# A change to a kernel

A Trainium2 kernel in raw Bass. Each change is traced through the code before it is run; then its result is given, and at the end why.

## The inputs

The reference program's inputs, by name, type and shape:

~~~text
x: float32 [12500, 128]
src: int32 [212500]
dst: int32 [212500]
edge_type_16: int32 [212500]
L0_gnn_weight: float32 [8, 128, 128]
L0_gnn_w_comp: float32 [16, 8]
L0_gnn_h_bias: float32 [128]
L1_gnn_W_neigh: float32 [128, 128]
L1_gnn_W_self: float32 [128, 128]
L1_gnn_b_self: float32 [128]
~~~

## The kernel

This version passes the check below. Parts that the changes do not touch are left out, as marked.

~~~python
import concourse.bass as bass
from concourse import mybir
from contextlib import ExitStack
import math
F32 = mybir.dt.float32
I32 = mybir.dt.int32
ALU = mybir.AluOpType
ACT = mybir.ActivationFunctionType
AX = mybir.AxisListType.X
BF16 = mybir.dt.bfloat16
DVE_ONLY = [mybir.EngineType.DVE]
P = 128
WIN = 16
CPG = 8
UNROLL = 8
SLOTS = 8
AHEAD = 8
WIDE_SLOTS = 4
TPH = 4
QUAD = TPH * P
SHIFT = 3 * QUAD
PLAIN = 24
# ... lines 23 to 28 left out
def gnn_kernel(nc, x_in, src, dst, etype, weight, w_comp, h_bias, w_neigh, w_self, b_self, x1_rows, out):
# ... lines 30 to 37 left out
    etiles = -(-n_edges // (P * P))
    chunks = etiles * P
    groups = chunks // CPG
# ... lines 41 to 50 left out
    nodes_p = tiles_p * P
    full_rows = ntiles * P
# ... lines 53 to 56 left out
    HALF = UNROLL // 2
# ... lines 58 to 70 left out
    for q in range(units):
        g0 = (plain_units + q) * UNROLL
# ... lines 73 to 77 left out
    def piece(q, h):
        g0 = (plain_units + q) * UNROLL
        before = sum(late_of(g) for g in range(g0, g0 + h))
        after = before + late_of(g0 + h)
# ... lines 82 to 85 left out
    with ctx:
        def sb(name, shape, dt=F32):
            return ctx.enter_context(nc.sbuf_tensor(name, shape, dt))
        def pb(name, shape):
            return ctx.enter_context(nc.psum_tensor(name, shape, F32))
        def sem(name):
            return ctx.enter_context(nc.semaphore(name))
        acc = sb("acc", [P, 2, nodes_p])
        mem = acc[:, :, :].rearrange("p k n -> p (k n)")
# ... lines 95 to 101 left out
        src_t = sb("src_t", [P, chunks + SLOTS * CPG], I32)
        rel_t = sb("rel_t", [P, chunks])
        base = sb("base", [1, chunks], I32)
        span = sb("span", [1, 2], I32)
        ident = sb("ident", [P, P])
        onesm = sb("onesm", [P, P])
        lane_i = sb("lane_i", [P, P], I32)
# ... lines 109 to 111 left out
        zeros_b = sb("zeros_b", [P, TPH, widest], BF16)
# ... lines 113 to 115 left out
        count_i = sb("count_i", [P, etiles + groups], I32)
        count_v = sb("count_v", [P, etiles + groups], I32)
        thr = sb("thr", [P, etiles + groups])
        padding = sb("padding", [P, etiles])
        expected = sb("expected", [P, etiles])
        lates = sb("lates", [P, etiles])
        lates8 = sb("lates8", [P, etiles])
        verdict = sb("verdict", [P, 8])
# ... lines 124 to 129 stand in the diff
        rel_l = sb("rel_l", [P, late_cols - PLAIN * CPG + CPG])
        base_l = sb("base_l", [1, late_cols - PLAIN * CPG + CPG], I32)
        late_b = sb("late_b", [P, UNROLL * CPG], BF16)
# ... lines 133 to 135 left out
        dst_1 = sb("dst_1", [P, UNROLL * CPG], I32)
        parts_i = sb("parts_i", [P, TPH, UNROLL * CPG], I32)
        deg_cols = sb("deg_cols", [P, ntiles])
        pos_i = sb("pos_i", [P, UNROLL * CPG], I32)
        place_i = sb("place_i", [P, 2, UNROLL * CPG], I32)
# ... lines 141 to 146 left out
        part_i = sb("part_i", [P, 1], I32)
# ... lines 148 to 150 left out
        bias_col = sb("bias_col", [P, 1])
# ... lines 152 to 166 left out
        zero = sb("zero", [P, 1])
# ... lines 168 to 173 left out
        work0 = first_layer(chunks).rearrange("p (t e) -> p t e", t=etiles)
# ... lines 175 to 194 left out
        src_i = sums[:, 0:chunks].rearrange("p (t e) -> p t e", t=etiles).bitcast(I32)
        dst_i = halves[:, 0:chunks].rearrange("p (t e) -> p t e", t=etiles).bitcast(I32)
        lo_and_end = stats[:, 0, :, :].rearrange("p a b -> p (a b)")[:, 0:etiles + 1]
        lo = lo_and_end[:, 0:etiles]
        flat = steps[:, :].rearrange("p (t e) -> p t e", t=etiles)
# ... lines 200 to 207 left out
        checks = ybank[0].rearrange("p (k e) -> p k e", k=TPH)
        next_lo = ybank[1][:, 0:etiles]
        tps = [pb(f"tps{i}", [P, TPH, P]) for i in range(2)]
# ... lines 211 to 213 left out
        lbank = [z[:, 0] for z in zbanks]
# ... lines 215 to 263 left out
        s_relc = sem("s_relc")
        s_set = sem("s_set")
        s_pad = sem("s_pad")
        s_ids = sem("s_ids")
# ... lines 268 to 270 left out
        s_bias = sem("s_bias")
# ... lines 272 to 274 left out
        s_srcf = sem("s_srcf")
        s_relf = sem("s_relf")
        s_lo = sem("s_lo")
        s_tr = sem("s_tr")
        s_trc = sem("s_trc")
        s_rowp = sem("s_rowp")
# ... lines 281 to 291 stand in the diff
            @block.sync
            def _(sp):
                sp.dma_start(src_i[:, 0, :], src[0:P * P].rearrange("(p e) -> p e", e=P)).then_inc(s_first, 16)
                sp.wait_ge(s_pad, 2)
                for dram, tile, t0 in ((dst, dst_i, 0), (src, src_i, 1)):
                    sp.dma_start(tile[:, t0:etiles - 1, :],
                                 dram[t0 * P * P:(etiles - 1) * P * P].rearrange("(t p e) -> p t e", p=P, e=P)).then_inc(s_ids, 16)
                    sp.dma_start(tile[0:last_tile_chunks, etiles - 1, :],
                                 dram[(etiles - 1) * P * P:full_chunks * P].rearrange("(p e) -> p e", e=P)).then_inc(s_ids, 16)
                    sp.dma_start(tile[last_tile_chunks:last_tile_chunks + 1, etiles - 1, 0:rest_edges],
                                 dram[full_chunks * P:n_edges].rearrange("(p e) -> p e", p=1)).then_inc(s_ids, 16)
                    if tile is dst_i:
                        sp.dma_start(bias_col[:, :], h_bias.rearrange("(p o) -> p o", o=1)).then_inc(s_bias, 16)
                sp.dma_start(wb, weight.rearrange("b i o -> i b o")).then_inc(s_w, 16)
                sp.dma_start(wn[:, :], w_neigh).then_inc(s_w, 16)
                sp.dma_start(ws[:, :], w_self).then_inc(s_w, 16)
                sp.dma_start(bself[:, :], b_self.rearrange("(p o) -> p o", p=1).to_broadcast([P, d])).then_inc(s_w, 16)
# ... lines 309 to 314 stand in the diff
                nc.gpsimd.iota(part_i[:, :], pattern=[[0, 1]], base=0, channel_multiplier=1).then_inc(s_const, 1)
                nc.gpsimd.iota(count_i[:, 0:etiles], pattern=[[P, etiles]], base=0, channel_multiplier=1).then_inc(s_const, 1)
                nc.gpsimd.iota(count_i[:, etiles:etiles + groups], pattern=[[1, groups]], base=0,
                               channel_multiplier=0).then_inc(s_const, 1)
                nc.gpsimd.memset(ident[:, :], 0.0).then_inc(s_pl, 1)
                pool.wait_ge(s_pl, 1)
                nc.gpsimd.affine_select(out=ident[:, :], in_=ident[:, :], compare_op=ALU.not_equal, fill=1.0, base=0,
                                        pattern=[[-1, P]], channel_multiplier=1).then_inc(s_const, 1)
                nc.gpsimd.memset(wc_blk[:, :, :], 0.0).then_inc(s_blk0, 1)
                nc.gpsimd.memset(src_t[:, chunks:chunks + SLOTS * CPG], 0).then_inc(s_const, 1)
# ... lines 325 to 330 left out
            @block.scalar
            def _(act):
                act.wait_ge(s_first, 16)
# ... lines 334 to 359 stand in the diff
                nc.vector.memset(src_i[:, etiles - 1, :], 0).then_inc(s_pad, 1)
                nc.vector.memset(zero[:, :], 0.0).then_inc(s_pad, 1)
                nc.vector.memset(onesm[:, :], 1.0)
# ... lines 363 to 366 left out
                nc.vector.memset(lo_and_end[:, etiles:etiles + 1], float(n_nodes))
# ... lines 368 to 373 left out
                nc.vector.tensor_scalar(padding[:, :], count_i[:, 0:etiles], float(full_chunks), None,
                                        ALU.is_ge).then_inc(s_dl, 1)
# ... lines 376 to 379 left out
                nc.vector.tensor_scalar(part_f[:, 1:2], part_f[:, 0:1], float(P // 2), None, ALU.is_ge).then_inc(s_dl, 1)
# ... lines 381 to 383 left out
                nc.vector.tensor_scalar(tri64[:, :], lanes[:, :], part_f[:, 0:1], None, ALU.is_ge).then_inc(s_dl, 1)
                dve.wait_ge(s_dl, 7)
                nc.vector.tensor_scalar(count_v[:, :], count_i[:, :], 2.0, -2.0 - 2.0 * BEHIND, ALU.mult,
                                        ALU.add).then_inc(s_dl, 1)
                nc.vector.tensor_scalar(xt[:, 0, :], lanes[:, :], float(P // 2), part_f[:, 1:2], ALU.is_ge,
                                        ALU.is_equal).then_inc(s_dl, 1)
                nc.vector.tensor_scalar(due[:, :], count_i[:, 0:etiles], QUAD / 8.5, -QUAD / 8.5, ALU.mult, ALU.add).then_inc(s_dl, 1)
                dve.wait_ge(s_dl, 10)
                nc.vector.tensor_scalar(count_v[:, :], count_v[:, :], 0.0, 3856.0, ALU.max, ALU.mult).then_inc(s_dl, 1)
                nc.vector.tensor_tensor(tri64[:, :], tri64[:, :], xt[:, 0, :], ALU.mult).then_inc(s_dl, 1)
# ... lines 394 to 396 left out
                nc.vector.tensor_scalar(thr[:, :], count_v[:, :], float(FRONT), float(QUAD), ALU.min,
                                        ALU.mult).then_inc(s_dl, 1)
                dve.wait_ge(s_dl, 14)
                nc.vector.scalar_tensor_tensor(out=thr[:, :], in0=count_i[:, :], scalar=float(PLAIN), in1=thr[:, :],
                                               op0=ALU.is_ge, op1=ALU.mult).then_inc(s_dl, 1)
                dve.wait_ge(s_dl, 15)
                nc.vector.tensor_scalar(expected[:, :], thr[:, 0:etiles], -early_share * P, P * 16.0 / 17.0, ALU.mult,
                                        ALU.add).then_inc(s_dl, 1)
                dve.wait_ge(s_ids, 96)
                nc.vector.tensor_reduce(lo, dst_i, AX, ALU.min).then_inc(s_dl, 1)
                nc.vector.tensor_scalar(work1, dst_i, float(n_nodes), None, ALU.min).then_inc(s_dl, 1)
                dve.wait_ge(s_dl, 18)
                nc.vector.tensor_scalar(lo, lo, float(n_nodes), None, ALU.min).then_inc(s_lo, 1)
# ... lines 410 to 413 left out
                nc.vector.tensor_tensor(apart, work0, thr[:, 0:etiles].unsqueeze(2).to_broadcast([P, etiles, P]),
                                        ALU.is_ge).then_inc(s_dl, 1)
                nc.vector.scalar_tensor_tensor(out=xt[:, 0, :], in0=work1[:, etiles - 1, :], scalar=float(n_nodes),
                                               in1=work1[:, etiles - 1, :], op0=ALU.is_lt, op1=ALU.mult).then_inc(s_dl, 1)
                nc.vector.tensor_reduce(hi[:, 0:etiles - 1], work1[:, 0:etiles - 1, :], AX, ALU.max).then_inc(s_dl, 1)
                nc.vector.tensor_tensor(flat[:, :, 0:P - 1], work1[:, :, 1:P], work1[:, :, 0:P - 1],
                                        ALU.subtract).then_inc(s_order, 1)
                dve.wait_ge(s_next, 1)
                nc.vector.tensor_tensor(flat[:, :, P - 1], next_lo, work1[:, :, P - 1], ALU.subtract).then_inc(s_order, 1)
                dve.wait_ge(s_dl, 21)
                nc.vector.tensor_reduce(lates[:, :], apart, AX, ALU.add).then_inc(s_dl, 1)
                nc.vector.tensor_reduce(hi[:, etiles - 1:etiles], xt[:, 0, :], AX, ALU.max).then_inc(s_dl, 1)
                dve.wait_ge(s_order, 2)
                nc.vector.tensor_reduce(loop_n[:, :], flat, AX, ALU.add).then_inc(s_order, 1)
                dve.wait_ge(s_dl, 23)
                dve.wait_ge(s_order, 3)
                nc.vector.tensor_tensor(lates[:, :], lates[:, :], loop_n[:, :], ALU.subtract).then_inc(s_order, 1)
                dve.wait_ge(s_order, 4)
                nc.vector.scalar_tensor_tensor(out=lates8[:, :], in0=padding[:, :], scalar=float(P), in1=lates[:, :],
                                               op0=ALU.mult, op1=ALU.add).then_inc(s_dl, 1)
                dve.wait_ge(s_dl, 24)
                nc.vector.scalar_tensor_tensor(out=lates[:, :], in0=padding[:, :], scalar=20.0, in1=lates[:, :],
                                               op0=ALU.mult, op1=ALU.add).then_inc(s_dl, 1)
# ... lines 437 to 439 left out
                nc.vector.tensor_tensor(apart, work0, work1, ALU.not_equal).then_inc(s_dl, 1)
                nc.vector.tensor_tensor(expected[:, :], hi, due[:, :], ALU.subtract).then_inc(s_dl, 1)
                nc.vector.tensor_tensor(due[:, :], due[:, :], lo, ALU.subtract).then_inc(s_dl, 1)
                nc.vector.tensor_tensor(padding[:, :], hi, lo, ALU.subtract).then_inc(s_dl, 1)
# ... lines 444 to 448 left out
                nc.vector.tensor_tensor(apart, apart, flat, ALU.mult).then_inc(s_order, 1)
                nc.vector.tensor_reduce(orders[:, 3:4], steps[:, :], AX, ALU.min).then_inc(s_order, 1)
                dve.wait_ge(s_order, 6)
                nc.vector.tensor_reduce(orders[:, 4:5], apart.rearrange("p t e -> p (t e)"), AX, ALU.max).then_inc(s_order, 1)
                dve.wait_ge(s_dl, 32)
                nc.vector.tensor_scalar(orders[:, 0:1], orders[:, 0:1], -1.0, None, ALU.add).then_inc(s_order, 1)
                nc.vector.tensor_scalar(orders[:, 3:4], orders[:, 3:4], -1.0, None, ALU.mult).then_inc(s_order, 1)
                nc.vector.tensor_scalar(orders[:, 2:3], verdict[:, 3:4], -float(SHIFT - WIN - 2 * QUAD), None,
                                        ALU.add).then_inc(s_dl, 1)
                dve.wait_ge(s_dl, 33)
                dve.wait_ge(s_order, 9)
                nc.vector.tensor_reduce(late[:, 0:1], orders[:, :], AX, ALU.max).then_inc(s_dl, 1)
                dve.wait_ge(s_dl, 34)
                nc.vector.tensor_tensor(late[0:1, 0:1], late[0:1, 0:1], lo[0:1, 0:1], ALU.max).then_inc(s_order, 1)
                for k, (q, m) in enumerate(quads):
                    dve.wait_ge(s_trr, k + 1)
                    nc.vector.tensor_copy(rel_t[:, q * P:(q + m) * P].rearrange("p (t e) -> p t e", t=m),
                                          tps[1][:, 0:m, :]).then_inc(s_relc, 1)
                dve.wait_ge(s_chk, 1)
# ... lines 468 to 473 stand in the diff
                wide_by = xout.rearrange("p s t f -> p (s t f)")[0:etiles, 0:8 * P].rearrange("p (s h c) -> p s h c", s=8, h=2)
                short_of = xin.rearrange("p s t f -> p (s t f)")[0:etiles, 0:8 * P].rearrange("p (s h c) -> p s h c", s=8, h=2)
                nc.vector.memset(wide_by, -FAR).then_inc(s_dl, 1)
# ... lines 477 to 494 left out
                for s in range(1, 9):
                    n = UNROLL * CPG - s
                    last = nc.vector.scalar_tensor_tensor(out=wide_by[:, s - 1, :, 0:n], in0=wide_by[:, s - 1, :, 0:n],
                                                          scalar=float(2 - REACH - P), in1=short_of[:, s - 1, :, 0:n],
                                                          op0=ALU.add, op1=ALU.min)
# ... lines 500 to 503 left out
                nc.vector.tensor_scalar(verdict[0:etiles, 4:5], verdict[0:etiles, 4:5], -float(DRIFT), None,
                                        ALU.add).then_inc(s_dl, 1)
                nc.vector.tensor_scalar(verdict[0:etiles, 5:6], verdict[0:etiles, 5:6], -1.0, -float(DRIFT), ALU.mult,
                                        ALU.add).then_inc(s_dl, 1)
                nc.vector.tensor_scalar(verdict[0:etiles, 6:7], verdict[0:etiles, 6:7], float(P), None,
                                        ALU.add).then_inc(s_dl, 1)
                dve.wait_ge(s_dl, 45)
                nc.vector.tensor_scalar(verdict[0:etiles, 7:8], verdict[0:etiles, 7:8], float(P - 1), None,
                                        ALU.add).then_inc(s_dl, 1)
                dve.wait_ge(s_dl, 49)
                nc.vector.tensor_reduce(late[0:etiles, 1:2], verdict[0:etiles, 3:8], AX, ALU.max).then_inc(s_dl, 1)
                dve.wait_ge(s_dl, 50)
# ... lines 516 to 527 stand in the diff
                nc.vector.tensor_scalar(flags[0:1, 2:3], flags[0:1, 0:1], float(WIN), None, ALU.is_lt).then_inc(s_dl, 1)
                dve.wait_ge(s_dl, 53)
                nc.vector.scalar_tensor_tensor(out=span[0:1, 1:2], in0=flags[0:1, 1:2], scalar=0.0,
                                               in1=flags[0:1, 2:3], op0=ALU.is_le, op1=ALU.mult).then_inc(s_dl, 1)
                dve.wait_ge(s_dl, 54)
                dve.wait_ge(s_w, 16 * (4 + CPG))
                dve.wait_ge(s_bias, 16)
            @block.tensor
            def _(pe):
                pe.wait_ge(s_const, 5)
                pe.wait_ge(s_firstf, 1)
                nc.tensor.transpose(tps[0][:, 0, :], work3, ident[:, :]).then_inc(s_firstt, 1)
                pe.wait_ge(w1.idx_ready, SLOTS)
                pe.wait_ge(s_relf, 1)
                pe.wait_ge(s_srcf, 1)
                for k, (q, m) in enumerate(quads):
                    if k:
                        pe.wait_ge(s_relc, k)
                    for j in range(m):
                        last = nc.tensor.transpose(tps[1][:, j, :], work2[:, q + j, :], ident[:, :])
                    last.then_inc(s_trr, 1)
                    if k == 0:
                        for j in range(m):
                            last = nc.tensor.transpose(tps[0][:, j, :], work0[:, q + j, :], ident[:, :])
                        last.then_inc(s_tr, 1)
                    if k == 0:
                        nc.tensor.matmul(next_lo, next_chunk, lo, start=True, stop=False)
                        nc.tensor.matmul(next_lo, next_tile, lo_and_end[:, 1:etiles + 1], start=False,
                                         stop=True).then_inc(s_next, 1)
                pe.wait_ge(s_tot, 1)
                nc.tensor.matmul(checks[0:etiles, 0, :], lates[:, :], tri64[:, :], start=True, stop=True)
# ... lines 559 to 572 stand in the diff
                for k, (q, m) in enumerate(quads):
                    if k:
                        pe.wait_ge(s_trc, k)
# ... lines 576 to 589 stand in the diff
        in_order = nc.values_load(span[0:1, 1:2], min_val=0, max_val=1,
                                  skip_runtime_bounds_check_because="a comparison's result")
        def gather_groups(pool, w, table, first=0):
            def body(i, us):
                for u in us:
                    s = u % SLOTS
                    pool.wait_ge(w.idx_ready, i * UNROLL + u + 1)
                    pool.sem_inc(w.turn, 1)
# ... lines 598 to 609 left out
        def forget_gathers(pool, w):
            for s in range(SLOTS):
                pool.wait_ge(w.gathered[s], groups // SLOTS * 16 * CPG)
            pool.dma_reset(range(w.gathered[0].num, w.gathered[-1].num + 1))
        def stage_first_indices(w):
            for s in range(SLOTS):
                nc.scalar.copy(idx[:, s, :], src_t[:, s * CPG:(s + 1) * CPG]).then_inc(w.idx_ready, 1)
        def stage_indices(w, i, u):
            nc.scalar.copy(idx[:, u % SLOTS, :],
                           src_t[:, bass.ds((i * UNROLL + u + SLOTS) * CPG, CPG)]).then_inc(w.idx_ready, 1)
# ... lines 620 to 625 left out
        def add_group(dve, w, i, u, ready, kinds):
# ... lines 627 to 631 left out
            for c in range(CPG):
# ... lines 633 to 635 left out
                add = nc.vector.tensor_tensor(target, target, yps[u % 2][:, 0:kinds, c, :], ALU.add)
                add.then_inc(w.rmw if c < CPG - 1 else w.group_added, 1)
        def next_sweep(dve, w):
            nc.vector.tensor_scalar(lane[:, :], lane[:, :], float(WIN), None, ALU.add).then_inc(w.moved, 1)
# ... lines 640 to 642 left out
        def load_relations_by_body(sp, w):
            def relations(i, h, count):
                for q in range(count):
                    g0 = (i * UNROLL + h * HALF + q) * group_edges
# ... lines 647 to 650 left out
            def last_half():
                e0 = full_chunks * P
                part = last_group_chunks * n_rels
# ... lines 654 to 658 left out
                g0 = last_group * group_edges
# ... lines 660 to 809 left out
        def normalise(act, n, k, s=0, m=TPH):
            act.wait_ge(n.factors, k + 1)
            act.sem_inc(n.step_a, 1)
# ... lines 813 to 826 left out
        with nc.If(in_order):
            rows_read = sem("rows_read")
            marked = sem("marked")
            late_seen = sem("late_seen")
# ... lines 831 to 850 left out
            late_parts = [y.rearrange("p (v k) -> p v k", v=TPH) for y in ybank]
# ... lines 852 to 855 left out
            lanes_p = tps[0][:, 0, :]
            parts_p = tps[0][:, 1:3, :].rearrange("p a b -> p (a b)").rearrange("p (v k) -> p v k", v=TPH)
            bself_p = tps[0][:, 3, :]
            table_step = 9 * P
            table_parts = 16 * (4 * -(-full_rows // table_step) + 2)
            all_quads = last_quad + 1
            staged_at = {done_at(k) + 1: k for k in range(all_quads)}
# ... lines 863 to 877 stand in the diff
                    engine.wait_ge(semaphore, count)
            def tiles_of(k):
                return last_tiles if k == last_quad else TPH
            def stores(k):
                return (k // 2) * 48 + (80 if k == last_quad else 48)
            def narrow(g):
                return g < PLAIN
# ... lines 885 to 912 left out
            with nc.Block() as block:
                @block.sync
                def _(sp):
                    def relations(m, q):
                        g = m * HALF + q
                        i, h = divmod(m, 2)
                        if g < last_group:
                            sp.dma_start(erep[:, h, q, :],
                                         etype[g * group_edges:(g + 1) * group_edges].rearrange("(c e) -> c e", c=CPG)
                                         .unsqueeze(1).to_broadcast([CPG, n_rels, P])).then_inc(w1.relations_in[h], 16)
                            return
                        e0 = full_chunks * P
                        part = last_group_chunks * n_rels
# ... lines 926 to 1054 left out
                def _(act):
# ... lines 1056 to 1064 left out
                    def stage_quad(k):
                        act.wait_ge(w1.group_added, done_at(k))
                        after(act, n1.product, k)
                        nc.scalar.copy(stage[:, 0:tiles_of(k)], mem[:, SHIFT + k * QUAD:SHIFT + k * QUAD + tiles_of(k) * P]
                                       ).then_inc(n1.staged, 1)
                    def clear_quad(k):
                        n0 = k * QUAD
                        act.wait_ge(n1.product, k + 1)
                        nc.scalar.copy(mem[:, SHIFT + n0:SHIFT + n0 + QUAD],
                                       zero[:, 0:1].to_broadcast([P, QUAD])).then_inc(n1.zeroed, 1)
                        act.wait_ge(stored1[k % 2], stores(k))
                        nc.scalar.copy(mem[:, 2 * SHIFT + n0:2 * SHIFT + n0 + QUAD],
                                       bias_col[:, 0:1].to_broadcast([P, QUAD])).then_inc(n1.zeroed, 1)
                    for g in range(groups + 6):
                        if g < groups:
# ... lines 1080 to 1085 stand in the diff
                            roots_of(n1, out_at[g])
                            normalise_quad(n1, out_at[g])
                        if g in cleared_at:
                            clear_quad(cleared_at[g])
                    for k in range(all_quads):
                        m = tiles_of(k)
                        act.wait_ge(n2.turned, k + 1)
                        after(act, n2.product, k)
                        nc.scalar.copy(xt[:, 0:m, :], tps[1][:, 0:m, :]).then_inc(n2.xt_ready, 1)
# ... lines 1095 to 1097 left out
                def _(dve):
                    def add_windows(n, k, base_n, sums):
# ... lines 1100 to 1102 left out
                        nc.vector.tensor_tensor(xout[:, k % 2, 0:m], xin[:, k % 2, 0:m], sums[:, 0:m, :],
                                                ALU.add).then_inc(n.added, 1)
# ... lines 1105 to 1115 left out
                    def quad_factors(n, k):
# ... lines 1117 to 1120 left out
                        nc.vector.scalar_tensor_tensor(out=shift[:, :], in0=mv[:, :, 0], scalar=-1.0, in1=rstd[:, :],
                                                       op0=ALU.mult, op1=ALU.mult).then_inc(n.factors, 1)
# ... lines 1123 to 1136 left out
                    def quad_means(k):
# ... lines 1138 to 1141 left out
                        nc.vector.tensor_tensor(xin[:, k % 2, 0:m], xin[:, k % 2, 0:m],
                                                bself_p.unsqueeze(1).to_broadcast([P, m, d]), ALU.add).then_inc(n2.rdeg, 1)
# ... lines 1144 to 1146 left out
                        nc.vector.tensor_tensor(own, own, tps[1][:, 0:m, :].rearrange("p t e -> p (t e)"),
                                                ALU.add).then_inc(n2.deg, 1)
                        dve.wait_ge(n2.deg, k + 1)
                        nc.vector.tensor_tensor(stage[:, 0:m].rearrange("p t e -> p (t e)"),
                                                mem[:, k * QUAD:k * QUAD + m * P], rdeg[:, k % 2, 0:m * P],
                                                ALU.mult).then_inc(n2.staged, 1)
# ... lines 1153 to 1158 left out
                    def scale(g):
                        m = g // HALF
                        after(dve, rows_read, g - 3)
                        nc.vector.tensor_tensor(
                            oh1[:, g % 4], rel_t[:, g * CPG:(g + 1) * CPG].unsqueeze(2).to_broadcast([P, CPG, WIN]),
                            lane[:, :].unsqueeze(1).to_broadcast([P, CPG, WIN]), ALU.is_equal).then_inc(w1.onehot, 1)
                        after(dve, w1.z_done, g - 3)
                        dve.wait_ge(w1.wc_ready, m + 1)
                        dve.wait_ge(w1.onehot, g + 1)
                        nc.vector.tensor_tensor(
                            a[:, g % 4], oh1[:, g % 4].unsqueeze(2).to_broadcast([P, CPG, n_bases, WIN]),
                            wcp[:, m % 2, g % HALF, :].rearrange("p (c b) -> p c b", c=CPG).unsqueeze(3)
                            .to_broadcast([P, CPG, n_bases, WIN]), ALU.mult).then_inc(w1.a_ready, 1)
                    def add_sums(g):
                        first = 1 if narrow(g) else 0
                        _, starts = nc.values_load_multi_w_load_instructions(
                            base[0:1, g * CPG:(g + 1) * CPG], engines=DVE_ONLY, min_val=0, max_val=n_nodes,
                            skip_runtime_bounds_check_because="clamped to the number of nodes, and acc is padded")
                        dve.wait_ge(w1.y_done, g + 1)
                        after(dve, w1.group_added, g)
                        for c in range(CPG):
                            target = kinds3[:, first:3, bass.ds(starts[c], WIN)]
                            if c:
# ... lines 1182 to 1209 stand in the diff
                        if g + 2 < groups:
# ... lines 1211 to 1216 stand in the diff
                    nc.vector.tensor_copy(lanes_p, lanes[:, :]).then_inc(ruled, 1)
                    nc.vector.scalar_tensor_tensor(out=rel_t[:, 0:PLAIN * CPG], in0=loops_b[:, 0:PLAIN * CPG],
                                                   scalar=float(4 * WIN), in1=rel_t[:, 0:PLAIN * CPG], op0=ALU.mult,
                                                   op1=ALU.add).then_inc(ruled, 1)
# ... lines 1221 to 1226 left out
                    def late_onehot(j):
                        if j < PLAIN:
# ... lines 1229 to 1231 left out
                        else:
                            c0 = (j - PLAIN) * CPG
# ... lines 1234 to 1243 left out
                    def add_late(j):
# ... lines 1245 to 1253 left out
                        for c in range(real):
# ... lines 1255 to 1257 left out
                            add = nc.vector.tensor_tensor(target, target, late_sums[j % 4][:, c, 0:wide_by], ALU.add)
                            add.then_inc(w2.rmw if c < real - 1 else w2.group_added, 1)
                    done = 0
                    def mark_late(q):
                        c0 = (plain_units + q) * unit_cols
                        nc.vector.scalar_tensor_tensor(out=late_b[:, :], in0=src_t[:, c0:c0 + unit_cols],
                                                       scalar=float(full_rows), in1=loops_b[:, c0:c0 + unit_cols],
                                                       op0=ALU.is_ge, op1=ALU.subtract).then_inc(step, 1)
                        nc.vector.tensor_copy(base_f[0:1, :], base[0:1, c0:c0 + unit_cols]).then_inc(bases_kept, 1)
                        dve.wait_ge(step, 8 * q + 1)
                        nc.vector.tensor_scalar(away[:, :], late_b[:, :], -float(P * P), float(P * P), ALU.mult,
                                                ALU.add).then_inc(step, 1)
                    def keep_totals(q):
                        c0 = (plain_units + q) * unit_cols
# ... lines 1272 to 1383 left out
                def _(pe):
                    def rows_arrived(n, g):
                        pe.wait_ge(n.gathered[g % SLOTS], (g // SLOTS + 1) * 16 * CPG)
                    def bank_free(kind, which):
# ... lines 1388 to 1393 stand in the diff
                        bank_free("quad", k)
                        pe.wait_ge(n1.staged, k + 1)
# ... lines 1396 to 1401 stand in the diff
                        for q in range(HALF):
                            last = nc.tensor.matmul(wcp[:, m % 2, q, :], eoh[:, m % 2, q, :],
                                                    wc_blk[:, :, :].rearrange("p c b -> p (c b)"), start=True, stop=True)
                        last.then_inc(w1.wc_ready, 1)
                    def sum_group(g):
                        after(pe, w1.z_copied, g - 1)
# ... lines 1408 to 1412 left out
                    def early_sums(g):
                        bank_free("group", g)
# ... lines 1415 to 1427 left out
                    for g in range(groups + 4):
                        if g % HALF == 2 and g // HALF + 1 < 2 * bodies:
                            scale_by_relation(g // HALF + 1)
                        if g < groups:
                            sum_group(g)
                        if 1 <= g <= groups:
                            project_group(g - 1)
                        if g < groups:
# ... lines 1436 to 1441 stand in the diff
                        nc.tensor.matmul(own_base[q % 2], onesm[0:1, :], base_f[0:1, :], start=True, stop=True).then_inc(totalled, 1)
                    def rank_late(q):
                        pe.wait_ge(totals_kept, q + 1)
# ... lines 1445 to 1447 left out
                    def pack_group(q, h):
# ... lines 1449 to 1454 left out
                        values = carried[:, t % UNROLL, 0:CPG * TPH * many].rearrange("p (c v k) -> p c v k", c=CPG, v=TPH)
# ... lines 1456 to 1720 left out
~~~

## The check

Each version is built for the chip and then run in the instruction-level simulator with its race detector on. The run must end, and the outputs must be finite and agree with the reference within bounds. A version can fail by a data race, a semaphore race, a deadlock, NaN or inf, wrong values, a read of memory that it has not written, or a refusal by the build. The simulator fills memory that was never written with NaN and refuses most reads of bytes that still belong to an earlier tile. The race detector takes semaphore waits and drains, with what follows from them, as order. Queue order serves between TensorE's matmuls and transposes, except in the row-tile case below; on another engine it does not order a compute instruction's write after an earlier compute instruction's read, whatever the distance. It also counts as data races, when nothing orders them, two engines on one PSUM bank and 32-partition quadrant, reads included; two matmuls from different row tiles of one tiling mode into one bank and quadrant; and two Pool instructions in which different Q7 cores both read or both write the same 16 partitions, the cores being counted from each operand's start partition. A wait on an engine's compute instruction covers its earlier compute instructions. Most reads of SBUF or PSUM bytes last written under another tensor's name are refused, padding included.

## Change 1, to the kernel above

~~~diff
--- before.py
+++ after.py
@@ -124,6 +124,7 @@
         steps = sb("steps", [P, etiles * P])
         part_f = sb("part_f", [P, 2])
         loops_b = sb("loops_b", [P, chunks], BF16)
+        base_rows = sb("base_rows", [etiles, P], I32)
         loop_n = sb("loop_n", [P, etiles])
         orders = sb("orders", [P, 5])
         idx_l = sb("idx_l", [P, late_cols - PLAIN * CPG + CPG], I32)
@@ -281,11 +282,14 @@
         s_tot = sem("s_tot")
         s_chk = sem("s_chk")
         s_next = sem("s_next")
+        s_base = sem("s_base")
+        s_based = sem("s_based")
         s_order = sem("s_order")
         s_loops = sem("s_loops")
         s_loopc = sem("s_loopc")
         table_in = sem("table_in")
         table = nc.dram_tensor("x_x1_rows", (2 * full_rows, 2 * d), F32, kind="Internal").ap()
+        base_dram = nc.dram_tensor("chunk_bases", (etiles, P), I32, kind="Internal").ap()
         deg_rows = nc.dram_tensor("deg_rows", (1, nodes_p), F32, kind="Internal").ap()
         quads = [(q, min(TPH, etiles - q)) for q in range(0, etiles, TPH)]
         with nc.Block() as block:
@@ -309,6 +313,12 @@
                 sp.wait_ge(s_blk0, 1)
                 for c in range(CPG):
                     sp.dma_start(wc_blk[c * n_rels:(c + 1) * n_rels, c, :], w_comp).then_inc(s_w, 16)
+                sp.wait_ge(s_base, 1)
+                sp.dma_start(base_dram, base_rows[:, :]).then_inc(s_based, 16)
+                sp.wait_ge(s_based, 16)
+                sp.dma_start(base[0:1, 0:chunks], base_dram.rearrange("t e -> (t e)").rearrange("(o k) -> o k", o=1)
+                             ).then_inc(s_based, 16)
+                sp.wait_ge(s_based, 32)
             @block.gpsimd
             def _(pool):
                 nc.gpsimd.iota(lane_i[:, :], pattern=[[1, P]], base=0, channel_multiplier=0).then_inc(s_const, 1)
@@ -334,26 +344,23 @@
                 nc.scalar.copy(work3, src_i[:, 0, :]).then_inc(s_firstf, 1)
                 act.wait_ge(s_firstt, 1)
                 nc.scalar.copy(idx[:, :, :].rearrange("p s c -> p (s c)"), tps[0][:, 0, 0:SLOTS * CPG]).then_inc(w1.idx_ready, SLOTS)
-                act.wait_ge(s_ids, 96)
-                nc.scalar.copy(work0, src_i).then_inc(s_srcf, 1)
-                act.wait_ge(s_bias, 16)
-                parts = [(0, SHIFT, zero), (SHIFT, 2 * SHIFT, bias_col), (2 * SHIFT, nodes_p // 2, zero),
-                         (nodes_p // 2, nodes_p, zero)]
-                assert len(parts) == len(quads)
+                parts = [(0, SHIFT, zero), (2 * SHIFT, nodes_p // 2, zero), (nodes_p // 2, nodes_p, zero),
+                         (SHIFT, 2 * SHIFT, bias_col)]
                 act.wait_ge(s_pad, 3)
+                for k, (b0, b1, fill) in enumerate(parts):
+                    if k == len(parts) - 1:
+                        act.wait_ge(s_ids, 96)
+                        nc.scalar.copy(work0, src_i).then_inc(s_srcf, 1)
+                        act.wait_ge(s_bias, 16)
+                    nc.scalar.copy(acc[:, 0, b0:b1], fill[:, 0:1].to_broadcast([P, b1 - b0])).then_inc(s_set, 1)
                 for k, (q, m) in enumerate(quads):
                     act.wait_ge(s_tr, k + 1)
                     nc.scalar.copy(src_t[:, q * P:(q + m) * P], tps[0][:, 0:m, :]).then_inc(s_trc, 1)
-                    b0, b1, fill = parts[k]
-                    nc.scalar.copy(acc[:, 0, b0:b1], fill[:, 0:1].to_broadcast([P, b1 - b0])).then_inc(s_set, 1)
-                for k, (q, m) in enumerate(quads):
-                    act.wait_ge(s_loops, k + 1)
-                    nc.scalar.copy(loops_b[:, q * P:(q + m) * P], tps[1][:, 0:m, :]).then_inc(s_loopc, 1)
                 act.wait_ge(s_dl, 1)
                 nc.scalar.activation(std[:, 0:1], onesm[:, 0:1], ACT.Sqrt).then_inc(s_al, 1)
                 act.wait_ge(s_al, 1)
-                act.wait_ge(s_set, len(quads))
-                act.wait_ge(s_loopc, len(quads))
+                act.wait_ge(s_set, len(parts))
+                act.wait_ge(s_trc, len(quads))
             @block.vector
             def _(dve):
                 nc.vector.memset(dst_i[:, etiles - 1, :], int(FAR)).then_inc(s_pad, 1)
@@ -468,6 +475,7 @@
                 seen = scratch[0:etiles, 2 * P:6 * P].rearrange("p (k e) -> p k e", k=TPH)
                 units_in = seen.rearrange("p k (h c) -> p k h c", h=2)
                 nc.vector.tensor_copy(seen, checks[0:etiles, :, :]).then_inc(s_dl, 1)
+                nc.vector.tensor_copy(base_rows[:, :], checks[0:etiles, 2, :]).then_inc(s_base, 1)
                 dve.wait_ge(s_dl, 35)
                 span8 = scratch[0:etiles, 0:P - 16].rearrange("p (h c) -> p h c", h=2)
                 gap1 = scratch[0:etiles, 6 * P:7 * P - 1]
@@ -516,12 +524,7 @@
                 dve.wait_ge(s_order, 10)
                 nc.vector.tensor_tensor(late[0:etiles, 0:1], late[0:etiles, 0:1], late[0:etiles, 1:2],
                                         ALU.max).then_inc(s_lo, 1)
-                for k, (q, m) in enumerate(quads):
-                    dve.wait_ge(s_rowp, k + 1)
-                    nc.vector.tensor_copy(base[0:1, q * P:(q + m) * P].rearrange("p (t e) -> p t e", t=m),
-                                          lbank[k % 2][0:1, 0:m, :]).then_inc(s_relc, 1)
-                dve.wait_ge(s_relc, 2 * len(quads))
-                dve.wait_ge(s_rowp, len(quads) + 1)
+                dve.wait_ge(s_rowp, 1)
                 nc.vector.tensor_reduce(flags[0:1, 0:2], lbank[0][0:1, 0:2, :], AX, ALU.max).then_inc(s_dl, 1)
                 dve.wait_ge(s_dl, 51)
                 nc.vector.tensor_copy(span[0:1, 0:1], flags[0:1, 0:1]).then_inc(s_dl, 1)
@@ -559,14 +562,6 @@
                 nc.tensor.matmul(checks[0:etiles, 1, :], lates8[:, :], tri64[:, :], start=True, stop=True)
                 nc.tensor.matmul(checks[0:etiles, 2, :], lo, ident[:, :], start=True, stop=True)
                 nc.tensor.matmul(checks[0:etiles, 3, :], hi, ident[:, :], start=True, stop=True).then_inc(s_chk, 1)
-                for k, (q, m) in enumerate(quads):
-                    if k >= 2:
-                        pe.wait_ge(s_relc, len(quads) + k - 1)
-                    for j in range(m):
-                        last = nc.tensor.matmul(lbank[k % 2][0:1, j, :], lo[:, q + j:q + j + 1], ident[:, :],
-                                                start=True, stop=True)
-                    last.then_inc(s_rowp, 1)
-                pe.wait_ge(s_relc, 2 * len(quads) - 1)
                 pe.wait_ge(s_lo, 3)
                 nc.tensor.matmul(lbank[0][0:1, 0, :], wide, ident[:, :], start=True, stop=True)
                 nc.tensor.matmul(lbank[0][0:1, 1, :], late[:, 0:1], ident[:, :], start=True, stop=True).then_inc(s_rowp, 1)
@@ -576,14 +571,6 @@
                         for j in range(m):
                             last = nc.tensor.transpose(tps[0][:, j, :], work0[:, q + j, :], ident[:, :])
                         last.then_inc(s_tr, 1)
-                pe.wait_ge(s_order, 2)
-                pe.wait_ge(s_relc, len(quads))
-                for k, (q, m) in enumerate(quads):
-                    if k:
-                        pe.wait_ge(s_loopc, k)
-                    for j in range(m):
-                        last = nc.tensor.transpose(tps[1][:, j, :], flat[:, q + j, :], ident[:, :])
-                    last.then_inc(s_loops, 1)
         nc.all_engine_barrier()
         span_v = nc.values_load(span[0:1, 0:1], min_val=0, max_val=n_nodes - 1,
                                 skip_runtime_bounds_check_because="a difference of two node numbers")
@@ -863,15 +850,18 @@
             turned_at = {done_at(k) + 2: k for k in range(all_quads)}
             out_at = {done_at(k) + 3: k for k in range(all_quads)}
             cleared_at = {done_at(k) + 5: k for k in range(all_quads)}
+            loops_at = {2 + 2 * k: k for k in range(len(quads))}
             banks = [ybank[0], ybank[1], tps[1][:, :, :].rearrange("p t e -> p (t e)")]
             users = []
             bank_of, held_by = {}, {}
             for g in range(groups + 6):
-                for use in ([("group", g)] if g < groups else []) + ([("quad", turned_at[g])] if g in turned_at else []):
+                for use in (([("group", g)] if g < groups else []) + ([("quad", turned_at[g])] if g in turned_at else [])
+                            + ([("loops", loops_at[g])] if g in loops_at else [])):
                     bank_of[use] = len(users) % len(banks)
                     held_by[use] = users[len(users) - len(banks)] if len(users) >= len(banks) else None
                     users.append(use)
             windows = {g: banks[bank_of["group", g]].rearrange("p (k c n) -> p k c n", k=4, c=CPG) for g in range(groups)}
+            loops_in = {k: banks[bank_of["loops", k]].rearrange("p (t e) -> p t e", t=TPH) for k in range(len(quads))}
             turned = {k: banks[bank_of["quad", k]].rearrange("p (t e) -> p t e", t=TPH) for k in range(all_quads)}
             def after(engine, semaphore, count):
                 if count > 0:
@@ -1080,6 +1070,10 @@
                             act.wait_ge(w1.z_done, g + 1)
                             after(act, w1.y_done, g - 1)
                             nc.scalar.copy(zsb[:, g % 2], zps[g % 2][:, :, :, :]).then_inc(w1.z_copied, 1)
+                        if g in loops_at:
+                            q, m = quads[loops_at[g]]
+                            act.wait_ge(s_loops, loops_at[g] + 1)
+                            nc.scalar.copy(loops_b[:, q * P:(q + m) * P], loops_in[loops_at[g]][:, 0:m, :]).then_inc(s_loopc, 1)
                         if g in staged_at:
                             stage_quad(staged_at[g])
                         if g in out_at:
@@ -1182,28 +1176,30 @@
                                 dve.wait_ge(w1.rmw, g * (CPG - 1) + c)
                             add = nc.vector.tensor_tensor(target, target, windows[g][:, first:3, c, :], ALU.add)
                             add.then_inc(w1.rmw if c < CPG - 1 else w1.group_added, 1)
-                    half_cols = (groups - PLAIN) * CPG // 2
-                    for part in range(2):
-                        c0 = PLAIN * CPG + part * half_cols
-                        g0 = etiles + c0 // CPG
+                    def mark_early():
+                        half_cols = (groups - PLAIN) * CPG // 2
                         away_rows = steps[:, 0:half_cols]
-                        after(dve, marked, 2 * part)
-                        nc.vector.tensor_tensor(
-                            away_rows.rearrange("p (g c) -> p g c", c=CPG),
-                            src_t[:, c0:c0 + half_cols].rearrange("p (g c) -> p g c", c=CPG),
-                            thr[:, g0:g0 + half_cols // CPG].unsqueeze(2).to_broadcast([P, half_cols // CPG, CPG]),
-                            ALU.is_ge).then_inc(marked, 1)
-                        dve.wait_ge(marked, 2 * part + 1)
-                        nc.vector.scalar_tensor_tensor(out=src_t[:, c0:c0 + half_cols], in0=away_rows,
-                                                       scalar=float(full_rows), in1=src_t[:, c0:c0 + half_cols],
-                                                       op0=ALU.mult, op1=ALU.add).then_inc(marked, 1)
-                    dve.wait_ge(marked, 4)
-                    dve.sem_inc(late_seen, 1)
-                    nc.vector.memset(mem[:, nodes_p:nodes_p + 2 * SHIFT], 0.0).then_inc(marked, 1)
-                    dve.wait_ge(marked, 5)
+                        dve.wait_ge(s_loopc, len(quads))
+                        for part in range(2):
+                            c0 = PLAIN * CPG + part * half_cols
+                            g0 = etiles + c0 // CPG
+                            after(dve, marked, 1 + 2 * part)
+                            nc.vector.tensor_tensor(
+                                away_rows.rearrange("p (g c) -> p g c", c=CPG),
+                                src_t[:, c0:c0 + half_cols].rearrange("p (g c) -> p g c", c=CPG),
+                                thr[:, g0:g0 + half_cols // CPG].unsqueeze(2).to_broadcast([P, half_cols // CPG, CPG]),
+                                ALU.is_ge).then_inc(marked, 1)
+                            dve.wait_ge(marked, 2 + 2 * part)
+                            nc.vector.scalar_tensor_tensor(out=src_t[:, c0:c0 + half_cols], in0=away_rows,
+                                                           scalar=float(full_rows), in1=src_t[:, c0:c0 + half_cols],
+                                                           op0=ALU.mult, op1=ALU.add).then_inc(marked, 1)
+                        dve.wait_ge(marked, 5)
+                        dve.sem_inc(late_seen, 1)
                     relations_onehot(0)
                     scale(0)
                     scale(1)
+                    nc.vector.memset(mem[:, nodes_p:nodes_p + 2 * SHIFT], 0.0).then_inc(marked, 1)
+                    dve.wait_ge(marked, 1)
                     for g in range(groups + 4):
                         if g % HALF == 1 and g // HALF + 1 < 2 * bodies:
                             relations_onehot(g // HALF + 1)
@@ -1211,6 +1207,8 @@
                             scale(g + 2)
                         if 2 <= g < groups + 2:
                             add_sums(g - 2)
+                        if g == PLAIN - UNROLL - 4:
+                            mark_early()
                         if g in out_at:
                             quad_done(out_at[g])
                     dve.wait_ge(n1.zeroed, 2 * all_quads)
@@ -1388,6 +1386,8 @@
                         holder = held_by[kind, which]
                         if holder and holder[0] == "group":
                             pe.wait_ge(w1.group_added, holder[1] + 1)
+                        elif holder and holder[0] == "loops":
+                            pe.wait_ge(s_loopc, holder[1] + 1)
                         elif holder:
                             pe.wait_ge(n1.added, holder[1] + 1)
                     def turn_quad(k):
@@ -1396,6 +1396,12 @@
                         for j in range(tiles_of(k)):
                             last = nc.tensor.transpose(turned[k][:, j, :], stage[:, j, :], ident[:, :])
                         last.then_inc(n1.product, 1)
+                    def turn_loops(k):
+                        bank_free("loops", k)
+                        q, m = quads[k]
+                        for j in range(m):
+                            last = nc.tensor.transpose(loops_in[k][:, j, :], flat[:, q + j, :], ident[:, :])
+                        last.then_inc(s_loops, 1)
                     def scale_by_relation(m):
                         after(pe, w1.a_ready, m * HALF)
                         pe.wait_ge(w1.eoh_ready, m + 1)
@@ -1436,6 +1442,8 @@
                             early_sums(g)
                         if g in turned_at:
                             turn_quad(turned_at[g])
+                        if g in loops_at:
+                            turn_loops(loops_at[g])
                     def total_late(q):
                         pe.wait_ge(bases_kept, q + 1)
                         nc.tensor.matmul(unit_totals[q % 2], late_b[:, :], ones_b[:, :], start=True, stop=True)
~~~

### Trace

1. Hunks in the diff's order.
 - a: new SBUF tile `base_rows` [etiles, 128] I32, 512 bytes per partition.
 - b: semaphores `s_base`, `s_based`; DRAM tensor `chunk_bases`.
 - c: SP stores `base_rows`, then loads `base`.
 - d: ACT fills three parts of `acc[:, 0]` earlier; its `loops_b` copies leave the prelude.
 - e: DVE copies `checks` row block 2 into `base_rows`.
 - f: DVE loses the `base` copies; `s_rowp` is waited at 1.
 - g: PE loses the `lo` row matmuls and the prelude transposes of `flat`.
 - h: `loops_at` becomes a third user of the bank rotation.
 - i: ACT copies `loops_in` inside the main loop.
 - j: DVE's marking becomes `mark_early()` at g = 12; the memset moves.
 - k: PE gains a `bank_free` branch and `turn_loops`.

2. Values of `base`. Question: does the round trip give the same layout? `matmul(checks[0:etiles, 2, :], lo, ident)` computes lo.T @ ident, so row t, column p holds lo[p, t]. The removed matmul put lo[:, q+j] at column (q+j)*128+p. `base_dram.rearrange("t e -> (t e)")` sends [t, p] to t*128+p: identical. The numbers are integer-valued and clamped at n_nodes, and VectorE casts them to I32 on write, reading one PSUM operand, which is legal.

3. Order of the round trip. DVE copies after `s_chk` 1 and increments `s_base` once. SP waits 1, stores, waits `s_based` 16, loads, waits 32. The Trainium skill, on DMA, says that only the full increment shows that data has landed, and that the issuing engine must wait before a dependent DMA; both waits are full. The two DMAs are never in flight together, so no partial counts mix. `base` is next read by DVE loads after `all_engine_barrier`, behind SP's wait. All etiles rows are written before being stored.

4. Prelude counts. `base_rows` increments `s_base`, not `s_dl`, so the `s_dl` 35 to 54 sequence is unchanged. `s_rowp` now has one increment, on the `late` matmul, and DVE waits 1. `s_relc` still reaches 4 from the `rel_t` copies; PE's remaining waits in the quad loop are k = 1..3. Removing the wait for 2*len(quads) leaves no printed waiter above that.
 Does `lbank[0]` lose its guard? The DVE `base` copies that it waited for are removed too; PE still waits `s_lo` 3 before writing it. The last `rel_t` read of `tps[1]` precedes DVE's later `s_dl` waits and the barrier, so group 2's use of that bank is ordered.

5. ACT's earlier fills. The removed assert shows four quads. Fills of (0, 1536), (2*SHIFT, nodes_p//2) and (nodes_p//2, nodes_p) now need only `s_pad` 3, the `zero` memset being the third printed increment. `s_set` reaches 4, matching `len(parts)`. Could a scratch view live in `acc[:, 0]`? The old part 0 ran after `s_tr` 1, while DVE still used `work0` and `work1`, so that part is clear. The other two formerly followed `s_tr` 2 or later, behind PE's `s_lo` 3. Where `first_layer`, `work1` and `work2` lie is left out. The deferred memset of `mem[:, nodes_p:...]` points to scratch in the second half of `acc`, which these fills do not touch. Nothing printed shows an overlap.
 Deadlock test: ACT does `s_srcf` after `s_ids` 96, then `s_bias` 16; both come from SP DMAs that need only `s_pad` 2. PE's first transposes then proceed.

6. Bank rotation by hand. Users by index: 0 G0, 1 G1, 2 G2, 3 L0, 4 G3, 5 G4, 6 L1, 7 G5, 8 G6, 9 L2, 10 G7, 11 G8, 12 L3, 13 G9, 14 G10, 15 G11, assuming no quad is due yet. Bank 0 goes G0, L0, L1, L2, L3, G11; bank 1 G1, G3, G5, G7, G9; bank 2 G2, G4, G6, G8, G10. PE issues `early_sums`, `turn_quad`, `turn_loops` in the same order as the list. L0 waits `w1.group_added` 1; L1 waits `s_loopc` 1; G11 waits `s_loopc` 4. Any quad enters the list in its PE order too, and a quad held by loops meets the new `elif`. Every handover waits for its reader, so no two engines share a bank.

7. Does the tighter rotation deadlock? L0 at PE g = 2 needs `add_sums(0)`, in DVE's g = 2. That follows `scale(4)`, which needs `z_done` 1 and `wc_ready` 2; PE issues `scale_by_relation(1)` at the head of its g = 2, fed by `scale(3)` and `relations_onehot(1)` from DVE's g = 1. `project_group(0)` is at PE g = 1, fed by ACT's g = 0 copy. G6 at PE g = 6 needs `add_sums(4)` in DVE's g = 6, behind `scale(8)`, which needs `wc_ready` 3; PE issued `scale_by_relation(2)` earlier in the same trip. ACT at g = 2 waits `s_loops` 1, having already copied z of group 2. The last loops trip, g = 8, waits `s_loopc` 3 from ACT's g = 6. All advance.

8. `flat` stays alive in `steps` until g = 8. Could `away_rows` overwrite it early? `mark_early` waits `s_loopc` 4, which follows ACT's copies of all four transposes, hence PE's reads. Its DVE writers finished before the barrier. `loops_b` is read by DVE only after that same wait in the printed lines.

9. `marked`. The memset makes 1 and is waited before any `add_sums`. Part 0: wait 1, compare makes 2, wait 2, update makes 3. Part 1: wait 3, then 4, wait 4, then 5, wait 5, `late_seen`. The reuse of `away_rows` by part 1 is behind 3, closing the write-after-read that VectorE queue order would not.

10. `src_t` columns from 192 change at DVE g = 12. Column 192 is the first of group 24, 12 groups on. `late_seen`'s waiter is left out; the marking depends on `s_loopc` 4 from g = 8 and, in DVE's program order, on `scale(14)` and sums up to group 10, so a waiter at that distance is reachable. A waiter at the loop's very start would hang, but no printed line puts it there.

11. Operands: the transposes write fp32 [128, 4, 128], one 2 KiB bank, from fp32 SBUF; ACT reads PSUM and writes BF16 in SBUF; DMA touches no PSUM. All are legal.

12. Weighing: no printed line gives a fault. The riskiest new access is the overwrite of `steps` at g = 12, closed by `dve.wait_ge(s_loopc, len(quads))`; the bank handovers are closed by the new `bank_free` branch. What remains is the unseen `late_seen` waiter and the scratch layout under the early fills. The forecast is a pass.

Verdict before the run: it passes the check (chance of passing: 77 in 100).

### Result

The version passed the check. It also gave the right result on a Trainium2 chip.

## Why change 1 passed

A near version deadlocked:

~~~text
DeadlockException: Deadlock detected!
simulate(): machine quiescent with 14 timeline(s) still parked — deadlock:
  Core 0: PE waits for DVE, DVE waits for PE.
  The program has branches, so an instruction said to be still to come may never run.
  Core 0: PE is stuck at I-37272 (Matmult, kernel.py:1403): group_added_o1 (Sem121) is 4 and must be >= 5. DVE I-10852 (TensorTensor, kernel.py:1177) would add 1, but comes 19 instructions after I-10775, where DVE is stuck; 203 more instructions would add to it.
[cut]
~~~

From that version to this one:

~~~diff
--- before.py
+++ after.py
@@ -851,5 +851,5 @@
             out_at = {done_at(k) + 3: k for k in range(all_quads)}
             cleared_at = {done_at(k) + 5: k for k in range(all_quads)}
-            loops_at = {4 + k: k for k in range(len(quads))}
+            loops_at = {2 + 2 * k: k for k in range(len(quads))}
             banks = [ybank[0], ybank[1], tps[1][:, :, :].rearrange("p t e -> p (t e)")]
             users = []
~~~

The weak point is the three-bank rotation in PE's main loop. With `loops_at = {2 + 2 * k: ...}`, the users run G0, G1, G2, L0, G3, G4, L1, G5, G6, L2 and so on. L0 waits for G0; each later loops use waits only for the loops use before it. Until quads enter, a group waits at worst for the group two before it.

That distance is the limit. DVE runs `add_sums(g - 2)` in trip g, after `scale(g + 2)`. At g = 6, `scale(8)` needs `w1.wc_ready` 3, and PE issues `scale_by_relation(2)` at the head of its own trip 6. G6, later in that trip, can then wait for `add_sums(4)`.

In the near version, `{4 + k: ...}` gives G4, L0, G5, L1, so L1 at PE trip 5 inherits G4's bank. `bank_free` asks for `w1.group_added` 5, which is the message's "is 4 and must be >= 5". `add_sums(4)` stands in DVE's trip 6 behind `scale(8)`, whose factor PE has not yet issued. The message names PE and DVE and puts DVE 19 instructions short of the add; that it is parked in `scale(8)` is likely, since the line is not printed. The deciding rule comes from the code: each engine issues in program order, and a bank wait must not need work behind it.

The trace in hindsight. Steps 6 and 7 decided it: the rotation list recounts correctly, and step 7's pair, G6 waiting for `add_sums(4)` behind `scale(8)` with `scale_by_relation(2)` "earlier in the same trip", is the very order that the near version broke. Step 7 worked out only L0, G6 and the last loops trip before "All advance"; step 6's "assuming no quad is due yet" rests on the left-out `done_at`. Step 12 ranked the overwrite of `steps` above this cycle. Steps 5 and 10 rested on left-out lines, the scratch layout and one waiter; the pass leaves no failure there in the runs made, in the simulator and on the chip.

To carry over. When a new user joins a rotation of PSUM banks, list the users in issue order and, for each bank wait, check that the awaited engine can reach that release without work the waiting engine issues later.
